# A change to a kernel

A Trainium2 kernel in raw Bass. Each change is traced through the code before it is run; then its result is given, and at the end why.

## The inputs

From the reference program:

~~~python
kernel_name = 'mk_hybrid_d4_jaxref_r8_7088c0'
~~~

The reference program's inputs, by name, type and shape:

~~~text
L0_attn_a_x: float32 [4, 512, 128]
L0_attn_a_c_attn_w: float32 [384, 128]
L0_attn_a_c_attn_b: float32 [384]
L0_attn_a_q2l_w: float32 [32, 8]
L0_attn_a_q2l_b: float32 [32]
L0_attn_a_kv2l_w: float32 [32, 8]
L0_attn_a_kv2l_b: float32 [32]
L0_attn_a_l2o_w: float32 [8, 32]
L0_attn_a_l2o_b: float32 [8]
L0_attn_a_wqk_w: float32 [32, 32]
L0_attn_a_wqk_b: float32 [32]
L0_attn_a_cproj_w: float32 [128, 128]
L0_attn_a_cproj_b: float32 [128]
L0_attn_b_w_qkv: float32 [384, 128]
L0_attn_b_w_fc: float32 [128, 128]
L0_attn_b_b_fc: float32 [128]
L0_attn_b_gamma: float32 [128]
L0_attn_b_beta: float32 [128]
L0_ffn_Wg: float32 [128, 8]
L0_ffn_W1: float32 [8, 128, 176]
L0_ffn_W2: float32 [8, 128, 176]
L0_ffn_W3: float32 [8, 176, 128]
L0_ffn_Ws1: float32 [128, 352]
L0_ffn_Ws2: float32 [128, 352]
L0_ffn_Ws3: float32 [352, 128]
L1_attn_a_norm_w: float32 [128]
L1_attn_a_a: float32 [16, 64, 64]
L1_attn_a_b: float32 [16, 8, 64]
L1_attn_a_c: float32 [16, 64, 8]
L1_attn_a_skip: float32 [16, 8]
L1_attn_a_w_out: float32 [128, 128]
L1_attn_a_b_out: float32 [128]
L1_attn_b_Wqkv: float32 [384, 128]
L1_attn_b_bqkv: float32 [384]
L1_attn_b_Wproj: float32 [128, 128]
L1_attn_b_bproj: float32 [128]
L1_attn_b_scale: float32 []
L1_ffn_router_weight: float32 [16, 128]
L1_ffn_e_bias: float32 [16]
L1_ffn_gate_w: float32 [16, 64, 128]
L1_ffn_up_w: float32 [16, 64, 128]
L1_ffn_down_w: float32 [16, 128, 64]
L1_ffn_sh_gate_w: float32 [128, 128]
L1_ffn_sh_up_w: float32 [128, 128]
L1_ffn_sh_down_w: float32 [128, 128]
L2_attn_a_in_proj_w: float32 [512, 128]
L2_attn_a_conv_w: float32 [256, 4]
L2_attn_a_conv_b: float32 [256]
L2_attn_a_x_proj_w: float32 [96, 256]
L2_attn_a_dt_proj_w: float32 [256, 64]
L2_attn_a_dt_proj_b: float32 [256]
L2_attn_a_A_log: float32 [256, 16]
L2_attn_a_D: float32 [256]
L2_attn_a_out_proj_w: float32 [128, 256]
L2_attn_b_in_proj_w: float32 [512, 128]
L2_attn_b_conv_w: float32 [256, 4]
L2_attn_b_conv_b: float32 [256]
L2_attn_b_x1_proj_w: float32 [40, 256]
L2_attn_b_dt1_proj_w: float32 [256, 8]
L2_attn_b_dt1_proj_b: float32 [256]
L2_attn_b_A1_log: float32 [256, 16]
L2_attn_b_D1: float32 [256]
L2_attn_b_x2_proj_w: float32 [40, 256]
L2_attn_b_dt2_proj_w: float32 [256, 8]
L2_attn_b_dt2_proj_b: float32 [256]
L2_attn_b_A2_log: float32 [256, 16]
L2_attn_b_D2: float32 [256]
L2_attn_b_out_proj_w: float32 [128, 256]
L2_ffn_w1_w: float32 [512, 128]
L2_ffn_w1_s: float32 [512]
L2_ffn_w2_w: float32 [512, 128]
L2_ffn_w2_s: float32 [512]
L2_ffn_h1_w: float32 [512, 512]
L2_ffn_h1_s: float32 [512]
L2_ffn_h2_w: float32 [512, 512]
L2_ffn_h2_s: float32 [512]
L2_ffn_w3_w: float32 [128, 512]
L2_ffn_w3_s: float32 [128]
L3_attn_a_Wq: float32 [256, 128]
L3_attn_a_Wk: float32 [256, 128]
L3_attn_a_Wv: float32 [256, 128]
L3_attn_a_Wo: float32 [128, 256]
L3_attn_b_Wk: float32 [128, 128]
L3_attn_b_Wv: float32 [128, 128]
L3_attn_b_Wr: float32 [128, 128]
L3_attn_b_Wo: float32 [128, 128]
L3_attn_b_time_decay: float32 [128]
L3_attn_b_time_first: float32 [128]
L3_ffn_phi_w: float32 [2048, 128]
L3_ffn_phi_b: float32 [2048]
L3_ffn_expert_w: float32 [64, 128, 128]
L3_ffn_expert_b: float32 [64, 128]
~~~

## The kernel

This version passes the check below. Parts that the changes do not touch are left out, as marked.

~~~python
from contextlib import ExitStack, contextmanager
import numpy as np
import concourse.bass as bass
from concourse import mybir
F32 = mybir.dt.float32
BF16 = mybir.dt.bfloat16
U32 = mybir.dt.uint32
ALU = mybir.AluOpType
ACT = mybir.ActivationFunctionType
AX = mybir.AxisListType
P = 128
BATCH, TIME = 4, 512
TOKENS = BATCH * TIME
CHUNK = 512
CHUNKS = TOKENS // CHUNK
TILES = TOKENS // P
QT = CHUNK // P
# ... lines 18 to 22 left out
        self.count = 0
@contextmanager
def stage(g, semaphores):
    nc = g.nc
    g.count += 1
    n = g.count
    with ExitStack() as ctx:
        def sb(name, shape, dtype=F32):
            return ctx.enter_context(nc.sbuf_tensor(f"{name}_{n}", shape, dtype))
        sems = [nc.alloc_semaphore(f"{name}_{n}") for name in semaphores.split()]
        yield sb, sems
        nc.clear_and_free_semaphores(sems)
        nc.all_engine_barrier()
def chunk(tensor, b):
    return tensor[:, bass.ds(b * CHUNK, CHUNK)]
def fixed(tensor, j):
    return tensor[:, j * CHUNK:(j + 1) * CHUNK]
def layernorm(g):
    nc, bank, x, y = g.nc, g.bank, g.resid, g.normed
    with stage(g, "table_there centred squared var_ready logged rstd_ready normed_ready") as (sb, sems):
        table_there, centred, squared, var_ready, logged, rstd_ready, normed_ready = sems
# ... lines 44 to 47 left out
            def _(pe):
                for j in range(CHUNKS):
                    nc.tensor.matmul(bank[j][:, :], g.centre, fixed(x, j), start=True, stop=True).then_inc(centred, 1)
                for j in range(CHUNKS):
                    pe.wait_ge(squared, j + 1)
                    nc.tensor.matmul(bank[4 + j][:, :], g.mean_of, fixed(sq, j), start=True, stop=True).then_inc(var_ready, 1)
            @block.vector
            def _(dve):
                for j in range(CHUNKS):
                    dve.wait_ge(rstd_ready, j + 1)
                    nc.vector.tensor_tensor(fixed(y, j), bank[j][:, :], fixed(rstd, j), ALU.mult).then_inc(normed_ready, 1)
# ... lines 59 to 70 left out
def latent_attention(g):
    nc, bank, w = g.nc, g.bank, g.w["l0a"]
    HEADS, HD, LAT, GROUPS, STEP = 16, 8, 32, 4, 4
# ... lines 74 to 78 left out
    MAXIMA = slice(96, 96 + 2 * STEP)
# ... lines 80 to 92 left out
        rest = sb("a_rest", [P, 2, CHUNK])
# ... lines 94 to 100 left out
        mx = sb("a_mx", [P, QT, 2 * STEP])
# ... lines 102 to 307 left out
            def _(pool):
                nc.gpsimd.memset(wide[:], 0.0).then_inc(cleared, 1)
                pool.wait_ge(cleared, 1)
                nc.gpsimd.memset(pvs[0:64, :, :], 0.0).then_inc(cleared, 1)
                pool.wait_ge(cleared, 2)
                nc.gpsimd.memset(pvs[64:P, :, :], 1.0).then_inc(cleared, 1)
                for half in range(2):
                    pool.wait_ge(cleared, 3 + half)
                    nc.gpsimd.memset(windows(half)[:, :, :, 64:64 + HD], 1.0).then_inc(cleared, 1)
# ... lines 317 to 389 left out
                def divide(half, n):
                    after(dve, y_half, n)
                    dve.wait_ge(half_kept, n + 1)
                    nc.vector.reciprocal(rd[:, :], pvs[64:P, half, :]).then_inc(recip_done, 1)
                    dve.wait_ge(recip_done, n + 1)
                    nc.vector.tensor_tensor(y[64 * half:64 * half + 64, :], pvs[0:64, half, :], rd[:, :], ALU.mult).then_inc(y_half, 1)
# ... lines 396 to 450 left out
    nc, bank = g.nc, g.bank
# ... lines 452 to 473 left out
            def _(act):
                act.wait_ge(logit_ready, 1)
                nc.scalar.activation(scores[:], bank[0][:, 0:TILES * experts].rearrange("p (t e) -> p t e", e=experts),
                                     router.squash).then_inc(score_kept, 1)
                router.scalar(nc, act, step)
                act.wait_ge(turned, 1)
                act.wait_ge(cleared, 2)
                nc.scalar.copy(g.rows[0:experts, :], spread).then_inc(hi_kept, 1)
            @block.gpsimd
            def _(pool):
                nc.gpsimd.memset(g.rows[:, :], 0.0).then_inc(cleared, 1)
                pool.wait_ge(cleared, 1)
                nc.gpsimd.memset(g.rows[96:97, :], 1.0).then_inc(cleared, 1)
# ... lines 487 to 499 left out
def chosen(nc, link, sb, g, name, values, pick, width):
    top = sb(f"{name}_top", [P, TILES, 8])
    at = sb(f"{name}_at", [P, TILES, 8], U32)
# ... lines 503 to 511 left out
    for k in range(pick):
        last = nc.vector.tensor_tensor(hot[k][:], g.iota[:, 0:width].unsqueeze(1).broadcast_to([P, TILES, width]),
# ... lines 514 to 517 left out
    count = [0]
# ... lines 519 to 532 left out
        top, (first, second) = chosen(nc, link, sb, self.g, "r_e", scores, 2, 8)
# ... lines 534 to 564 left out
        total = sb("r_total", [P, TILES])
# ... lines 566 to 577 left out
        _, (g1, g2) = chosen(nc, link, sb, self.g, "r_g", group, 2, 4)
# ... lines 579 to 582 left out
        _, hot = chosen(nc, link, sb, self.g, "r_e", biased, 4, 16)
# ... lines 584 to 592 left out
    nc, bank, w = g.nc, g.bank, g.w[router.pack]
# ... lines 594 to 629 left out
                def _(act):
                    with act.Fori(0, CHUNKS) as b:
                        for m in range(tiles):
                            act.wait_ge(gate_ready, b * tiles + m + 1)
                            if m >= 2:
                                act.wait_ge(product_done, b * tiles + m - 1)
                            nc.scalar.activation(gate[:, m % 2, :], bank[m % 2][:, :], ACT.Silu).then_inc(gated, 1)
# ... lines 637 to 658 left out
    nc, bank, w = g.nc, g.bank, g.w["l0b"]
# ... lines 660 to 668 left out
        mx = sb("p_mx", [P, QT])
        exp = sb("p_exp", [P, CHUNK])
        total = sb("p_total", [P, QT])
        inv = sb("p_inv", [P, QT])
# ... lines 673 to 751 left out
def recurrent_heads(g):
    nc, bank, w = g.nc, g.bank, g.w["l1a"]
    PAIRS, S, BLOCK = 8, 64, 8
    GROUP = PAIRS // 2
    WIDTH = GROUP * BATCH
    TURN = 2 * BLOCK
    TURNS, SPAN = TIME // TURN, 128
# ... lines 759 to 764 left out
        drive, summed, state, rest, last = (drive0, drive1), (summed0, summed1), (state0, state1), (rest0, rest1), (last0, last1)
        at = sb("h_at", [P, PAIRS * P])
        left = sb("h_left", [P, PAIRS * P])
# ... lines 768 to 770 left out
        xt = sb("h_xt", [P, TIME, BATCH])
# ... lines 772 to 859 left out
                def keep(blk, i):
                    for grp in range(2):
                        pool.wait_ge(state[grp], i * TURN + blk * BLOCK + BLOCK + 1)
                    nc.gpsimd.tensor_copy(hist[:, bass.ds(i * TURN + blk * BLOCK, BLOCK), :, :],
                                          ring[:, blk * BLOCK:(blk + 1) * BLOCK, :, 0, :]).then_inc(kept, 1)
# ... lines 865 to 927 left out
    nc, bank, w = g.nc, g.bank, g.w["l1b"]
# ... lines 929 to 955 left out
            def _(act):
                act.wait_ge(g.loaded["l1b"], 16)
                with act.Fori(0, CHUNKS) as b:
                    for i in range(2):
                        act.wait_ge(lowered, b * 2 + i + 1)
                        nc.scalar.activation(e[:, i, :], e[:, i, :], ACT.Exp).then_inc(exp_ready, 1)
                    act.wait_ge(proj_ready, b * 3 + 3)
                    nc.scalar.activation(v[:, :], bank[2][:, :], ACT.Identity, bias=w["bqkv"][:, 2:3]).then_inc(v_kept, 1)
# ... lines 964 to 1001 left out
    nc, bank, w = g.nc, g.bank, g.w["l2f"]
    HID = 4
    with stage(g, "gate_ready gated up_ready h_ready act_ready act_done out_ready resid_done") as (sb, sems):
        gate_ready, gated, up_ready, h_ready, act_ready, act_done, out_ready, resid_done = sems
# ... lines 1006 to 1068 left out
def selective_scan(g, pack, ranks):
    nc, bank, w = g.nc, g.bank, g.w[pack]
    N, TAPS, BR = 16, 4, len(ranks)
    ITEMS = 2 * N
    with stage(g, "decay_ready negated skip_ready cleared in_ready x_kept z_ready tap_done conv_done u_ready dt_ready bc_ready dt_kept "
# ... lines 1074 to 1094 left out
        zero = sb("s_zero", [P, CHUNK], BF16)
# ... lines 1096 to 1101 left out
        log, inv, pos = conv[:, 0, :, :], conv[:, 1, :, :], y
        halves = g.banks[0:2, 0:CHUNK]
        with nc.Block() as block:
# ... lines 1105 to 1162 left out
            def _(act):
# ... lines 1164 to 1167 left out
                with act.Fori(0, CHUNKS) as b:
# ... lines 1169 to 1178 left out
                    for r, rank in enumerate(ranks):
# ... lines 1180 to 1184 left out
                        for half in range(2):
                            act.wait_ge(delta_ready, turn * 2 + half + 1)
                            nc.scalar.activation(mag[:, half, :], bank[half][:, :], ACT.Abs,
                                                 bias=w[f"dtb{r}"][:, half:half + 1]).then_inc(abs_done, 1)
# ... lines 1189 to 1309 left out
def unit_attention(g):
    nc, bank, w = g.nc, g.bank, g.w["l3a"]
    HEADS, HD = 4, 64
    with stage(g, "x_kept proj_ready v_ready lowered exp_ready raised squared ss_ready rooted logged inv_ready unit_ready "
# ... lines 1314 to 1316 left out
        xb = sb("u_xb", [P, CHUNK])
# ... lines 1318 to 1325 left out
        with nc.Block() as block:
            @block.tensor
            def _(pe):
                pe.wait_ge(g.loaded["l3a"], 16)
                pe.wait_ge(ones_set, 1)
                with pe.Fori(0, CHUNKS) as b:
# ... lines 1332 to 1336 left out
                    for t in range(QT):
                        mm = nc.tensor.matmul(bank[4 + t // 2][:, t % 2 * 256:t % 2 * 256 + 256], xb[:, t * P:(t + 1) * P], w["wv"],
                                              start=True, stop=True)
                    mm.then_inc(v_ready, 1)
                    for m in range(4):
                        pe.wait_ge(squared, b * 4 + m + 1)
                        mm = nc.tensor.matmul(bank[m][:, :], g.same64, e[:, m, :], start=True, stop=True)
# ... lines 1344 to 1363 left out
                    for half in range(2):
                        mm = nc.tensor.matmul(bank[5][:, :], w["wo"][:, half * P:(half + 1) * P], y[:, half, :],
# ... lines 1366 to 1391 left out
            def _(pool):
                nc.gpsimd.memset(vw[:, :, :, HD:2 * HD], 1.0).then_inc(ones_set, 1)
            @block.vector
            def _(dve):
                nc.vector.memset(g.mark, 0.0).then_inc(resid_done, 1)
                def weigh(b, h):
                    dve.wait_ge(den_inv, b * HEADS + h + 1)
                    nc.vector.tensor_tensor(y[HD * (h % 2):HD * (h % 2) + HD, h // 2, :], bank[6 + h % 2][0:HD, :], rd[:, h % 2, :],
                                            ALU.mult).then_inc(y_ready, 1)
# ... lines 1401 to 1427 left out
def decayed_sum(g):
    nc, bank, w = g.nc, g.bank, g.w["l3b"]
    with stage(g, "rate_ready decay_ready bonus_ready filled spread first_set proj_ready k_kept gate_ready kv_ready scanned "
# ... lines 1431 to 1435 left out
        keep = sb("w_keep", [P, CHUNK])
# ... lines 1437 to 1441 left out
        with nc.Block() as block:
# ... lines 1443 to 1465 left out
            def _(dve):
                nc.vector.memset(keep[:, :], 1.0).then_inc(filled, 1)
                nc.vector.memset(s[:, 0:1], 0.0).then_inc(first_set, 1)
                nc.vector.memset(g.mark, 0.0).then_inc(resid_done, 1)
                dve.wait_ge(filled, 1)
                dve.wait_ge(decay_ready, 1)
                nc.vector.tensor_scalar(keep[:, :], keep[:, :], decay[:, :], None, ALU.mult).then_inc(spread, 1)
# ... lines 1473 to 1475 left out
                with dve.Fori(0, CHUNKS) as b:
# ... lines 1477 to 1480 left out
                    nc.vector.tensor_tensor_scan(s[:, 1:1 + CHUNK], keep[:, :], kv[:, :], 0.0, ALU.mult, ALU.add).then_inc(scanned, 1)
                    dve.wait_ge(scanned, b + 1)
                    nc.vector.scalar_tensor_tensor(out=y[:, :], in0=kv[:, :], scalar=bonus[:, :], in1=s[:, 0:CHUNK],
                                                   op0=ALU.mult, op1=ALU.add).then_inc(summed, 1)
                    dve.wait_ge(summed, b + 1)
                    dve.wait_ge(gate_ready, b + 1)
                    nc.vector.tensor_tensor(y[:, :], y[:, :], gate[:, :], ALU.mult).then_inc(y_ready, 1)
                    dve.wait_ge(out_ready, b + 1)
                    nc.vector.tensor_tensor(chunk(g.resid, b), chunk(g.resid, b), bank[3][:, :], ALU.add).then_inc(resid_done, 1)
def soft_experts(g):
    nc, bank, w = g.nc, g.bank, g.w["l3f"]
    SLOTS, EXPERTS, SLOT = 2048, 64, 32
    PARTS, STILES = SLOTS // CHUNK, SLOTS // P
# ... lines 1494 to 1596 stand in the diff
                        dve.wait_ge(hi_kept, c + 1)
                        nc.vector.tensor_tensor(left[:, at], w["phi_b"][:, at], bias[:, at], ALU.subtract).then_inc(rest, 1)
                        dve.wait_ge(rest, c + 1)
                        for r in (32, 64):
                            nc.vector.tensor_copy(bias[r:r + 32, at], left[r:r + 32, at]).then_inc(mid_kept, 1)
                        dve.wait_ge(mid_kept, 2 * c + 2)
# ... lines 1603 to 1638 stand in the diff
                        nc.tensor.matmul(bank[4 + j][:, :], g.mean_of, fixed(sq, j), start=True, stop=True).then_inc(var_ready, 1)
                    for j in range(PARTS):
                        pe.wait_ge(tanh_ready, j + 1)
                        for i in range(4 * j, 4 * j + 4):
                            at = slice(i % 4 * P, (i % 4 + 1) * P)
                            nc.tensor.matmul(bank[j][:, at], w["of_expert"][:, i * P:(i + 1) * P], w["expert_b"], start=True, stop=True)
                            for q in range(4):
                                n = 4 * i + q
                                mm = nc.tensor.matmul(bank[j][SLOT * q:SLOT * (q + 1), at], z[:, n * SLOT:(n + 1) * SLOT],
# ... lines 1648 to 1653 stand in the diff
                        act.wait_ge(centred, j + 1)
                        nc.scalar.activation(fixed(sq, j), fixed(z, j), ACT.Square).then_inc(squared, 1)
                    for j in range(PARTS):
                        act.wait_ge(var_ready, j + 1)
                        nc.scalar.activation(fixed(rstd, j), bank[4 + j][:, :], ACT.Ln, bias=g.eps5).then_inc(logged, 1)
                    for j in range(PARTS):
                        act.wait_ge(logged, j + 1)
                        nc.scalar.activation(fixed(rstd, j), fixed(rstd, j), ACT.Exp, scale=-0.5).then_inc(rstd_ready, 1)
                    for j in range(PARTS):
                        act.wait_ge(scaled, j + 1)
                        nc.scalar.activation(fixed(z, j), fixed(z, j), ACT.Tanh).then_inc(tanh_ready, 1)
                    for j in range(PARTS):
                        act.wait_ge(y_ready, j + 1)
                        nc.scalar.copy(yt[:, 4 * j:4 * j + 4, :].rearrange("p i h -> p (i h)"), bank[j][:, :]).then_inc(y_kept, 1)
# ... lines 1668 to 1674 stand in the diff
                    for j in range(PARTS):
# ... lines 1676 to 1839 stand in the diff
    return m.reshape(-1, P, m.shape[1]).transpose(1, 0, 2).reshape(P, -1)
def blocks(shape, places):
    out = np.zeros(shape, np.float32)
    for r, c, m in places:
        out[r:r + m.shape[0], c:c + m.shape[1]] = m
    return out
def constants():
    eye = np.eye(P, dtype=np.float32)
    k, q = np.meshgrid(np.arange(P), np.arange(P), indexing="ij")
    bf = {"ident": eye, "mask_qk": np.where(q > k, MASKED, 0.0), "mask_kq": np.where(k > q, MASKED, 0.0)}
# ... lines 1850 to 1860 left out
    bf["ones3"] = blocks((P, P), [(r, 0, np.ones((1, P))) for r in (0, 32, 64)])
    f = {"mean_of": np.full((P, P), 1.0 / P), "ident": eye, "ones": np.ones((P, P)),
         "causal": np.concatenate([k <= q, np.ones((P, CHUNK - P))], axis=1), "same8": (k // 8 == q // 8), "same64": (k // 64 == q // 64), "mod32": (k % 32 == q % 32),
# ... lines 1864 to 1869 left out
def rotary():
    inv = (1.0 / 10000.0 ** (np.arange(0, 32, 2, dtype=np.float32) / np.float32(32))).astype(np.float32)
# ... lines 1872 to 1962 left out
        def sb(name, shape, dtype=F32):
            return ctx.enter_context(nc.sbuf_tensor(name, shape, dtype))
        g.resid = sb("resid", [P, TOKENS])
        g.normed = sb("normed", [P, TOKENS])
        g.mark = sb("mark", [P, 1])[:, :]
        g.mark2 = sb("mark2", [P, 2])
        psum = ctx.enter_context(nc.psum_tensor("psum", [P, 8, CHUNK], F32))
        g.bank = [psum[:, i, :] for i in range(8)]
# ... lines 1971 to 1983 left out
        g.ident_bf, g.mask_qk, g.mask_kq, g.ones3 = (cbf[n] for n in ("ident", "mask_qk", "mask_kq", "ones3"))
# ... lines 1985 to 1996 left out
                def _(sp):
                    sp.dma_start(g.resid[:, :], args["x"]).then_inc(x_loaded, 16)
                    sp.dma_start(tensors["c32"], args["c32"]).then_inc(g.loaded["c32"], 16)
                    sp.dma_start(wide[:, :], args["cbf"]).then_inc(table_loaded, 16)
                    sp.wait_ge(x_loaded, 16)
                    sp.wait_ge(g.loaded["c32"], 16)
                @block.vector
                def _(dve):
                    dve.wait_ge(table_loaded, 16)
                    nc.vector.tensor_copy(bf[:, :], wide[:, :]).then_inc(table_cast, 1)
# ... lines 2007 to 2009 left out
                def _(sp):
                    for k in blocks:
                        sp.dma_start(tensors[k], args[k]).then_inc(g.loaded[k], 16)
# ... lines 2013 to 2015 left out
                def _(sp):
                    for k in blocks:
                        sp.wait_ge(g.loaded[k], 16)
# ... lines 2019 to 2021 left out
        for part, blocks in ((slice(0, 1), ("l0a", "l2a", "l3a")), (slice(1, 4), ("l0f", "l0b")),
                             (slice(4, 8), ("l1a", "l1f", "l1b")),
                             (slice(8, 12), ("l2f", "l2b")), (slice(12, 16), ("l3f", "l3b"))):
# ... lines 2025 to 2037 left out
            def _(sp):
                sp.dma_start(args["out"], g.resid[:, :]).then_inc(out_stored, 16)
                sp.wait_ge(out_stored, 16)
class Banks:
    def __init__(self, psum):
        self.psum = psum
# ... lines 2044 to 2075 left out
~~~

## The check

Each version is built for the chip and then run in the instruction-level simulator with its race detector on. The run must end, and the outputs must be finite and agree with the reference within bounds. A version can fail by a data race, a semaphore race, a deadlock, NaN or inf, wrong values, a read of memory that it has not written, or a refusal by the build. The simulator fills memory that was never written with NaN and refuses most reads of bytes that still belong to an earlier tile. The race detector takes semaphore waits and drains, with what follows from them, as order. Queue order serves between TensorE's matmuls and transposes, except in the row-tile case below; on another engine it does not order a compute instruction's write after an earlier compute instruction's read, whatever the distance. It also counts as data races, when nothing orders them, two engines on one PSUM bank and 32-partition quadrant, reads included; two matmuls from different row tiles of one tiling mode into one bank and quadrant; and two Pool instructions in which different Q7 cores both read or both write the same 16 partitions, the cores being counted from each operand's start partition. A wait on an engine's compute instruction covers its earlier compute instructions. Most reads of SBUF or PSUM bytes last written under another tensor's name are refused, padding included.

## Change 1, to the kernel above

~~~diff
--- before.py
+++ after.py
@@ -1494,103 +1494,155 @@
     PE_ = CHUNK // SLOT
     LOW, HIGH = -33000.0, 65000.0
     g.count += 1
+    spill = nc.dram_tensor(f"x_spill_{g.count}", (TILES, P, SLOTS), F32).ap()
     with ExitStack() as ctx:
         yt = ctx.enter_context(nc.sbuf_tensor(f"x_yt_{g.count}", [P, STILES, P], F32))
-        with stage(g, "cleared hi_kept rest mid_kept rest2 bias_set x_kept turned xt_kept logit_ready max_ready lowered exp_ready "
-                      "sum_ready inv_ready share_ready added") as (sb, sems):
-            (cleared, hi_kept, rest, mid_kept, rest2, bias_set, x_kept, turned, xt_kept, logit_ready, max_ready, lowered, exp_ready,
-             sum_ready, inv_ready, share_ready, added) = sems
-            zero = sb("x_zero", [P, CHUNK], BF16)
-            xb = sb("x_xb", [P, 2, CHUNK])
-            xt = sb("x_xt", [P, 2, QT, P])
+        with stage(g, "hi_kept rest mid_kept rest2 bias_set turned xt_kept logit_ready max_ready lowered raw_kept exp_ready "
+                      "sum_ready inv_ready share_ready added across_max across_low across_exp across_sum across_inv across_ready "
+                      "flipped flip_kept spilled") as (sb, sems):
+            (hi_kept, rest, mid_kept, rest2, bias_set, turned, xt_kept, logit_ready, max_ready, lowered, raw_kept, exp_ready,
+             sum_ready, inv_ready, share_ready, added, across_max, across_low, across_exp, across_sum, across_inv, across_ready,
+             flipped, flip_kept, spilled) = sems
+            xt = sb("x_xt", [P, TILES, P])
             bias = sb("x_bias", [96, SLOTS], BF16)
-            left = sb("x_left", [96, SLOTS])
-            share = sb("x_share", [P, 4, SLOTS])
-            mx = sb("x_mx", [P, 4, EXPERTS])
-            total = sb("x_total", [P, 4, EXPERTS])
-            TURN = 2 * QT
-            TURNS = TOKENS // P // TURN
-            def part(t, c):
-                return share[:, t % 4, c * CHUNK:(c + 1) * CHUNK]
+            share = sb("x_share", [P, 2, SLOTS])
+            raw = sb("x_raw", [P, 3, SLOTS])
+            flip = sb("x_flip", [P, 2, STILES, P])
+            mx = sb("x_mx", [P, 2, EXPERTS])
+            total = sb("x_total", [P, 2, EXPERTS])
+            mx2 = sb("x_mx2", [P, 2, SLOT])
+            total2 = sb("x_total2", [P, 2, SLOT])
+            left = raw[0:96, 0, :]
+            TURN = bank[7]
+            SUMS = 3
+            def part(n, c):
+                return share[:, n % 2, c * CHUNK:(c + 1) * CHUNK]
             def by_expert(x):
                 return x.rearrange("p (n s) -> p n s", s=SLOT)
+            def by_slot(x):
+                return x.rearrange("p (n s) -> p s n", s=SLOT)
+            def logit(n, c):
+                return bank[(n * PARTS + c) % 3]
             with nc.Block() as block:
                 @block.tensor
                 def _(pe):
                     pe.wait_ge(g.loaded["l3f"], 16)
-                    pe.wait_ge(cleared, 3)
-                    def add_tile(t, n):
-                        pe.wait_ge(share_ready, n + 3)
-                        for c in range(PARTS):
-                            mm = nc.tensor.matmul(bank[4 + c][:, :], xt[:, t // QT % 2, t % QT, :], part(t, c), start=False, stop=True,
-                                                  skip_group_check=True)
-                        mm.then_inc(added, 1)
-                    for c in range(PARTS):
-                        nc.tensor.matmul(bank[4 + c][:, :], g.ident_bf, zero[:, :], start=True, stop=True)
+                    def logits(n, c):
+                        i = n * PARTS + c
+                        if i >= 3:
+                            pe.wait_ge(lowered, i - 2)
+                            pe.wait_ge(raw_kept, i - 2)
+                        nc.tensor.matmul(logit(n, c), g.ones3[0:96, :], bias[:, c * CHUNK:(c + 1) * CHUNK], start=True, stop=False)
+                        nc.tensor.matmul(logit(n, c), g.normed[:, n * P:(n + 1) * P], w["phi"][:, c * CHUNK:(c + 1) * CHUNK],
+                                         start=False, stop=True).then_inc(logit_ready, 1)
+                    def add_tile(n, c):
+                        if not 0 <= n < TILES:
+                            return
+                        pe.wait_ge(share_ready, n + 1)
+                        pe.wait_ge(xt_kept, n // QT + 1)
+                        nc.tensor.matmul(bank[SUMS + c], xt[:, n, :], part(n, c), start=(n == 0), stop=(n == TILES - 1),
+                                         skip_group_check=True).then_inc(added, 1)
+                    def flip_part(n, q):
+                        if not 0 <= n < TILES:
+                            return
+                        pe.wait_ge(across_ready, n + 1)
+                        pe.wait_ge(xt_kept, CHUNKS)
+                        if n or q:
+                            pe.wait_ge(flip_kept, n * PARTS + q)
+                        for k in range(QT):
+                            at = (q * QT + k) * P
+                            mm = nc.tensor.transpose(TURN[:, k * P:(k + 1) * P], raw[:, n % 3, at:at + P], g.ident)
+                        mm.then_inc(flipped, 1)
+                    for q in range(CHUNKS):
+                        if q:
+                            pe.wait_ge(xt_kept, q)
+                        for k in range(QT):
+                            at = (q * QT + k) * P
+                            mm = nc.tensor.transpose(TURN[:, k * P:(k + 1) * P], g.normed[:, at:at + P], g.ident)
+                        mm.then_inc(turned, 1)
                     pe.wait_ge(bias_set, PARTS)
-                    with pe.Fori(0, TURNS) as i:
-                        for t in range(TURN):
-                            n = i * TURN + t
-                            half = t // QT
-                            if t % QT == 0:
-                                pe.wait_ge(x_kept, i * 2 + half + 1)
-                            if t % QT == 1:
-                                pe.wait_ge(xt_kept, i * 2 + half + 1)
-                            for c in range(PARTS):
-                                pe.wait_ge(lowered, n * PARTS + c + 1)
-                                nc.tensor.matmul(bank[c][:, :], g.ones3[0:96, :], bias[:, c * CHUNK:(c + 1) * CHUNK],
-                                                 start=True, stop=False)
-                                nc.tensor.matmul(bank[c][:, :], xb[:, half, t % QT * P:(t % QT + 1) * P],
-                                                 w["phi"][:, c * CHUNK:(c + 1) * CHUNK], start=False, stop=True).then_inc(logit_ready, 1)
-                            add_tile((t - 2) % TURN, n - 2)
-                            if t % QT == 0:
-                                pe.wait_ge(lowered, n * PARTS + PARTS + 1)
-                                for q in range(QT):
-                                    mm = nc.tensor.transpose(bank[0][:, q * P:(q + 1) * P], xb[:, half, q * P:(q + 1) * P], g.ident)
-                                mm.then_inc(turned, 1)
-                    for t in (TURN - 2, TURN - 1):
-                        add_tile(t, TOKENS // P - TURN + t)
+                    for n in range(TILES + 2):
+                        if n < TILES:
+                            for c in range(3):
+                                logits(n, c)
+                        flip_part(n - 2, 0)
+                        if n < TILES:
+                            logits(n, 3)
+                        flip_part(n - 2, 1)
+                        add_tile(n - 1, 0)
+                        flip_part(n - 2, 2)
+                        add_tile(n - 1, 1)
+                        flip_part(n - 2, 3)
+                        add_tile(n - 1, 2)
+                        add_tile(n - 1, 3)
                 @block.scalar
                 def _(act):
-                    nc.scalar.copy(xb[:, 0, :], fixed(g.normed, 0)).then_inc(x_kept, 1)
-                    act.wait_ge(cleared, 3)
-                    with act.Fori(0, TURNS) as i:
-                        for t in range(TURN):
-                            half = t // QT
-                            for c in range(PARTS):
-                                act.wait_ge(lowered, (i * TURN + t) * PARTS + PARTS + c + 1)
-                                nc.scalar.activation(part(t, c), part(t, c), ACT.Exp).then_inc(exp_ready, 1)
-                                if t % QT == 0 and c == 0:
-                                    act.wait_ge(turned, i * 2 + half + 1)
-                                    nc.scalar.copy(xt[:, half, :, :].rearrange("p t c -> p (t c)"), bank[0][:, :]).then_inc(xt_kept, 1)
-                            if t % QT == 1:
-                                nc.scalar.copy(xb[:, 1 - half, :], chunk(g.normed, (i * 2 + half + 1) & (CHUNKS - 1))).then_inc(x_kept, 1)
+                    def keep(n, c):
+                        i = n * PARTS + c
+                        act.wait_ge(logit_ready, i + 1)
+                        if n >= 3 and c == 0:
+                            act.wait_ge(flipped, (n - 2) * PARTS)
+                        if n == 0:
+                            act.wait_ge(bias_set, PARTS)
+                        nc.scalar.copy(raw[:, n % 3, c * CHUNK:(c + 1) * CHUNK], logit(n, c)).then_inc(raw_kept, 1)
+                    def raise_e(n, c):
+                        act.wait_ge(lowered, n * PARTS + c + 1)
+                        nc.scalar.activation(part(n, c), part(n, c), ACT.Exp).then_inc(exp_ready, 1)
+                    def raise_across(n):
+                        if not 0 <= n < TILES:
+                            return
+                        act.wait_ge(across_low, n + 1)
+                        nc.scalar.activation(raw[:, n % 3, :], raw[:, n % 3, :], ACT.Exp).then_inc(across_exp, 1)
+                    def keep_flip(n, q):
+                        if not 0 <= n < TILES:
+                            return
+                        act.wait_ge(flipped, n * PARTS + q + 1)
+                        if n >= 2:
+                            act.wait_ge(spilled, (n - 1) * 16)
+                        nc.scalar.copy(flip[:, n % 2, q * QT:(q + 1) * QT, :].rearrange("p i t -> p (i t)"), TURN).then_inc(flip_kept, 1)
+                    for q in range(CHUNKS):
+                        act.wait_ge(turned, q + 1)
+                        nc.scalar.copy(xt[:, q * QT:(q + 1) * QT, :].rearrange("p t c -> p (t c)"), TURN).then_inc(xt_kept, 1)
+                    for n in range(TILES + 2):
+                        if n < TILES:
+                            keep(n, 0)
+                            keep(n, 1)
+                            raise_e(n, 0)
+                        raise_across(n - 1)
+                        if n < TILES:
+                            keep(n, 2)
+                            raise_e(n, 1)
+                        keep_flip(n - 2, 0)
+                        if n < TILES:
+                            keep(n, 3)
+                            raise_e(n, 2)
+                        keep_flip(n - 2, 1)
+                        if n < TILES:
+                            raise_e(n, 3)
+                        keep_flip(n - 2, 2)
+                        keep_flip(n - 2, 3)
                 @block.gpsimd
                 def _(pool):
-                    nc.gpsimd.memset(zero[:, :], 0.0).then_inc(cleared, 1)
-                    nc.gpsimd.memset(xt[:, 1, QT - 2:QT, :], 0.0).then_inc(cleared, 1)
-                    nc.gpsimd.memset(share[:, 2:4, :], 1.0).then_inc(cleared, 1)
-                    def divide(t, n):
-                        pool.wait_ge(inv_ready, n + 2)
-                        pool.wait_ge(exp_ready, n * PARTS + 2 * PARTS)
-                        e = by_expert(share[:, t % 4, :])
-                        nc.gpsimd.tensor_tensor(e, e, total[:, t % 4, :].unsqueeze(2).broadcast_to([P, EXPERTS, SLOT]),
-                                                ALU.mult).then_inc(share_ready, 1)
-                    pool.wait_ge(cleared, 3)
-                    with pool.Fori(0, TURNS) as i:
-                        for t in range(TURN):
-                            divide((t - 1) % TURN, i * TURN + t - 1)
-                    divide(TURN - 1, TOKENS // P - 1)
+                    def over_slots(x):
+                        return x.unsqueeze(2).broadcast_to([P, EXPERTS, SLOT])
+                    def over_experts(x):
+                        return x.unsqueeze(1).broadcast_to([P, EXPERTS, SLOT])
+                    for n in range(TILES + 1):
+                        if n < TILES:
+                            e = by_expert(raw[:, n % 3, :])
+                            pool.wait_ge(across_max, n + 1)
+                            nc.gpsimd.tensor_tensor(e, e, over_experts(mx2[:, n % 2, :]), ALU.subtract).then_inc(across_low, 1)
+                        if n >= 1:
+                            e = by_expert(raw[:, (n - 1) % 3, :])
+                            pool.wait_ge(across_inv, n)
+                            nc.gpsimd.tensor_tensor(e, e, over_experts(total2[:, (n - 1) % 2, :]), ALU.mult).then_inc(across_ready, 1)
+                        if n < TILES:
+                            e = by_expert(share[:, n % 2, :])
+                            pool.wait_ge(inv_ready, n + 1)
+                            nc.gpsimd.tensor_tensor(e, e, over_slots(total[:, n % 2, :]), ALU.mult).then_inc(share_ready, 1)
                 @block.vector
                 def _(dve):
                     dve.wait_ge(g.loaded["l3f"], 16)
-                    nc.vector.memset(g.mark, 0.0).then_inc(lowered, PARTS)
-                    dve.wait_ge(lowered, PARTS)
-                    nc.vector.memset(g.mark, 0.0).then_inc(exp_ready, PARTS)
-                    dve.wait_ge(exp_ready, PARTS)
-                    nc.vector.memset(g.mark, 0.0).then_inc(added, 2)
-                    dve.wait_ge(added, 2)
-                    nc.vector.memset(g.mark, 0.0).then_inc(share_ready, 1)
                     for c in range(PARTS):
                         at = slice(c * CHUNK, (c + 1) * CHUNK)
                         nc.vector.tensor_copy(bias[:, at], w["phi_b"][:, at]).then_inc(hi_kept, 1)
@@ -1603,36 +1655,64 @@
                         nc.vector.tensor_tensor(left[64:96, at], left[64:96, at], bias[64:96, at], ALU.subtract).then_inc(rest2, 1)
                         dve.wait_ge(rest2, c + 1)
                         nc.vector.tensor_copy(bias[64:96, at], left[64:96, at]).then_inc(bias_set, 1)
-                    def total_of(t, n):
-                        dve.wait_ge(exp_ready, n * PARTS + 2 * PARTS)
-                        nc.vector.tensor_reduce(total[:, t % 4, :], by_expert(share[:, t % 4, :]), AX.X, ALU.add).then_inc(sum_ready, 1)
-                        dve.wait_ge(sum_ready, n + 2)
-                        nc.vector.reciprocal(total[:, t % 4, :], total[:, t % 4, :]).then_inc(inv_ready, 1)
-                    dve.wait_ge(cleared, 3)
-                    with dve.Fori(0, TURNS) as i:
-                        for t in range(TURN):
-                            n = i * TURN + t
+                    def lower(n, c):
+                        i = n * PARTS + c
+                        m = mx[:, n % 2, c * PE_:(c + 1) * PE_]
+                        dve.wait_ge(logit_ready, i + 1)
+                        nc.vector.tensor_reduce(m, by_expert(logit(n, c)), AX.X, ALU.max).then_inc(max_ready, 1)
+                        if n >= 2 and c == 0:
+                            dve.wait_ge(added, (n - 1) * PARTS)
+                        dve.wait_ge(max_ready, i + 1)
+                        nc.vector.tensor_tensor(by_expert(part(n, c)), by_expert(logit(n, c)),
+                                                m.unsqueeze(2).broadcast_to([P, PE_, SLOT]), ALU.subtract).then_inc(lowered, 1)
+                    def sum_across(n):
+                        dve.wait_ge(across_exp, n + 1)
+                        if n >= 2:
+                            dve.wait_ge(across_ready, n - 1)
+                        nc.vector.tensor_reduce(total2[:, n % 2, :], by_slot(raw[:, n % 3, :]), AX.X, ALU.add).then_inc(across_sum, 1)
+                        dve.wait_ge(across_sum, n + 1)
+                        nc.vector.reciprocal(total2[:, n % 2, :], total2[:, n % 2, :]).then_inc(across_inv, 1)
+                    for n in range(TILES + 1):
+                        if n < TILES:
                             for c in range(PARTS):
-                                m = mx[:, t % 4, c * PE_:(c + 1) * PE_]
-                                dve.wait_ge(logit_ready, n * PARTS + c + 1)
-                                nc.vector.tensor_reduce(m, by_expert(bank[c][:, :]), AX.X, ALU.max).then_inc(max_ready, 1)
-                                if c == 0:
-                                    dve.wait_ge(added, n + 1)
-                                dve.wait_ge(max_ready, n * PARTS + c + 1)
-                                nc.vector.tensor_tensor(by_expert(part(t, c)), by_expert(bank[c][:, :]),
-                                                        m.unsqueeze(2).broadcast_to([P, PE_, SLOT]), ALU.subtract).then_inc(lowered, 1)
-                            total_of((t - 1) % TURN, n - 1)
-                    total_of(TURN - 1, TOKENS // P - 1)
-        with stage(g, "bounded mean_ready centred squared var_ready logged rstd_ready scaled tanh_ready y_ready y_kept") as (sb, sems):
-            bounded, mean_ready, centred, squared, var_ready, logged, rstd_ready, scaled, tanh_ready, y_ready, y_kept = sems
+                                lower(n, c)
+                            dve.wait_ge(raw_kept, (n + 1) * PARTS)
+                            if n >= 2:
+                                dve.wait_ge(across_low, n - 1)
+                            nc.vector.tensor_reduce(mx2[:, n % 2, :], by_slot(raw[:, n % 3, :]), AX.X, ALU.max).then_inc(across_max, 1)
+                        if n >= 1:
+                            sum_across(n - 1)
+                        if n < TILES:
+                            dve.wait_ge(exp_ready, (n + 1) * PARTS)
+                            if n >= 2:
+                                dve.wait_ge(share_ready, n - 1)
+                            nc.vector.tensor_reduce(total[:, n % 2, :], by_expert(share[:, n % 2, :]), AX.X, ALU.add).then_inc(sum_ready, 1)
+                            dve.wait_ge(sum_ready, n + 1)
+                            nc.vector.reciprocal(total[:, n % 2, :], total[:, n % 2, :]).then_inc(inv_ready, 1)
+                @block.sync
+                def _(sp):
+                    for n in range(TILES):
+                        sp.wait_ge(flip_kept, (n + 1) * PARTS)
+                        sp.dma_start(spill[n], flip[:, n % 2, :, :].rearrange("p i t -> p (i t)")).then_inc(spilled, 16)
+                    sp.wait_ge(spilled, TILES * 16)
+        with stage(g, "bounded mean_ready centred squared var_ready logged rstd_ready scaled tanh_ready y_ready y_kept "
+                      "fetched0 fetched1 fetched2 weighed resid_done") as (sb, sems):
+            (bounded, mean_ready, centred, squared, var_ready, logged, rstd_ready, scaled, tanh_ready, y_ready, y_kept,
+             fetched0, fetched1, fetched2, weighed, resid_done) = sems
+            UNIT, RING = 2, 3
+            UNITS = TILES // UNIT
+            WIDTH = UNIT * P
+            fetched = (fetched0, fetched1, fetched2)
             z = sb("x_z", [P, SLOTS])
             sq = sb("x_sq", [P, SLOTS])
             rstd = sb("x_rstd", [P, SLOTS])
+            flat = sb("x_flat", [P, RING, UNIT, STILES, P])
+            SUMS = 3
             with nc.Block() as block:
                 @block.tensor
                 def _(pe):
                     for j in range(PARTS):
-                        pe.wait_ge(bounded, j + 1)
+                        pe.wait_ge(bounded, PARTS)
                         nc.tensor.matmul(bank[j][:, :], g.mean_of, fixed(z, j), start=True, stop=True).then_inc(mean_ready, 1)
                     for j in range(PARTS):
                         pe.wait_ge(squared, j + 1)
@@ -1648,6 +1728,17 @@
                                                       w["expert_w"][:, n * P:(n + 1) * P], start=False, stop=True,
                                                       skip_group_check=True)
                         mm.then_inc(y_ready, 1)
+                    pe.wait_ge(logged, PARTS)
+                    for u in range(UNITS):
+                        pe.wait_ge(fetched[u % RING], (u // RING + 1) * 16)
+                        if u >= 4:
+                            pe.wait_ge(resid_done, u - 3)
+                        for i in range(STILES):
+                            if u == 0 and i % 4 == 0:
+                                pe.wait_ge(y_kept, i // 4 + 1)
+                            mm = nc.tensor.matmul(bank[4 + u % 4][:, 0:WIDTH], yt[:, i, :], flat[:, u % RING, :, i, :],
+                                                  start=(i == 0), stop=(i == STILES - 1))
+                        mm.then_inc(weighed, 1)
                 @block.scalar
                 def _(act):
                     for j in range(PARTS):
@@ -1668,7 +1759,7 @@
                 @block.vector
                 def _(dve):
                     for j in range(PARTS):
-                        nc.vector.tensor_scalar(fixed(z, j), bank[4 + j][:, :], LOW, HIGH, ALU.max, ALU.min).then_inc(bounded, 1)
+                        nc.vector.tensor_scalar(fixed(z, j), bank[SUMS + j][:, :], LOW, HIGH, ALU.max, ALU.min).then_inc(bounded, 1)
                     for j in range(PARTS):
                         dve.wait_ge(mean_ready, j + 1)
                         nc.vector.tensor_tensor(fixed(z, j), fixed(z, j), bank[j][:, :], ALU.subtract).then_inc(centred, 1)
@@ -1676,164 +1767,17 @@
                         dve.wait_ge(rstd_ready, j + 1)
                         dve.wait_ge(centred, j + 1)
                         nc.vector.tensor_tensor(fixed(z, j), fixed(z, j), fixed(rstd, j), ALU.mult).then_inc(scaled, 1)
-        with stage(g, "logit_ready kept max_step quarter_kept quarter_max max_spread low_dve low_pool exp_ready partial sum_ready "
-                      "inv_ready share_dve share_pool weighed resid_done") as (sb, sems):
-            (logit_ready, kept, max_step, quarter_kept, quarter_max, max_spread, low_dve, low_pool, exp_ready, partial, sum_ready,
-             inv_ready, share_dve, share_pool, weighed, resid_done) = sems
-            lt = sb("x_lt", [P, 2, STILES, CHUNK])
-            top = sb("x_top", [P, CHUNK])
-            side = sb("x_side", [SLOT, 3, CHUNK])
-            inv = sb("x_inv", [P, CHUNK])
-            acc = sb("x_acc", [P, CHUNK])
-            on_pool = [i for i in range(STILES) if i % 4 == 3]
-            on_dve = [i for i in range(STILES) if i % 4 != 3]
-            ADDED = 12
-            AHEAD = STILES // 2
-            def tile(b, i):
-                if isinstance(b, int):
-                    return lt[:, b % 2, i, :]
-                return lt[:, bass.ds(b & 1, 1), i, :].rearrange("p o t -> p (o t)")
-            def wait_for(eng, i, b, by_dve, by_pool):
-                if i in on_pool:
-                    eng.wait_ge(by_pool, b * len(on_pool) + on_pool.index(i) + 1)
-                else:
-                    eng.wait_ge(by_dve, b * len(on_dve) + on_dve.index(i) + 1)
-            with nc.Block() as block:
-                @block.tensor
-                def _(pe):
-                    def logits(b, i):
-                        if not (isinstance(b, int) and b == 0 and i < 4):
-                            pe.wait_ge(kept, b * STILES + i - 3)
-                        nc.tensor.matmul(bank[i % 4][:, :], w["phi"][:, i * P:(i + 1) * P], chunk(g.normed, b),
-                                         start=True, stop=True).then_inc(logit_ready, 1)
-                    def weigh(b, i):
-                        wait_for(pe, i, b, share_dve, share_pool)
-                        if i == 0 and not (isinstance(b, int) and b == 0):
-                            pe.wait_ge(resid_done, b)
-                        nc.tensor.matmul(bank[5][:, :], yt[:, i, :], tile(b, i), start=(i == 0),
-                                         stop=(i == STILES - 1)).then_inc(weighed, 1)
-                    def sums(b):
-                        for i in range(ADDED, STILES):
-                            pe.wait_ge(exp_ready, b * STILES + i + 1)
-                            if i == ADDED and not (isinstance(b, int) and b == 0):
-                                pe.wait_ge(inv_ready, b)
-                            nc.tensor.matmul(bank[4][:, :], g.mod32, tile(b, i), start=(i == ADDED), stop=False)
-                        pe.wait_ge(partial, b * (ADDED - 1) + ADDED - 1)
-                        nc.tensor.matmul(bank[4][:, :], g.mod32, acc[:, :], start=False, stop=True).then_inc(sum_ready, 1)
-                    for b in range(2):
-                        for i in range(STILES):
-                            logits(b, i)
-                    sums(0)
-                    with pe.Fori(1, CHUNKS - 1) as b:
-                        for i in range(STILES):
-                            weigh(b - 1, i)
-                            logits(b + 1, i)
-                        sums(b)
-                    for i in range(STILES):
-                        weigh(CHUNKS - 2, i)
-                    sums(CHUNKS - 1)
-                    for i in range(STILES):
-                        weigh(CHUNKS - 1, i)
-                @block.scalar
-                def _(act):
-                    def keep(b, i):
-                        act.wait_ge(logit_ready, b * STILES + i + 1)
-                        if not (isinstance(b, int) and b < 2):
-                            act.wait_ge(weighed, (b - 2) * STILES + i + 1)
-                        nc.scalar.activation(tile(b, i), bank[i % 4][:, :], ACT.Identity, bias=w["phi_bc"][:, i:i + 1]).then_inc(kept, 1)
-                    def raise_e(b, i):
-                        wait_for(act, i, b, low_dve, low_pool)
-                        nc.scalar.activation(tile(b, i), tile(b, i), ACT.Exp).then_inc(exp_ready, 1)
-                    def mixed(b):
-                        for i in range(AHEAD):
-                            keep(b + 1, i)
-                        for i in range(AHEAD):
-                            raise_e(b, i)
-                            keep(b + 1, AHEAD + i)
-                        for i in range(AHEAD, STILES):
-                            raise_e(b, i)
-                    for i in range(STILES):
-                        keep(0, i)
-                    mixed(0)
-                    with act.Fori(1, CHUNKS - 1) as b:
-                        mixed(b)
-                    for i in range(STILES):
-                        raise_e(CHUNKS - 1, i)
-                @block.gpsimd
-                def _(pool):
-                    def lower_and_add(b):
-                        pool.wait_ge(max_spread, b * 4 + 4)
-                        for i in on_pool:
-                            nc.gpsimd.tensor_tensor(tile(b, i), tile(b, i), top[:, :], ALU.subtract).then_inc(low_pool, 1)
-                        for i in range(1, ADDED):
-                            pool.wait_ge(exp_ready, b * STILES + i + 1)
-                            if i > 1:
-                                pool.wait_ge(partial, b * (ADDED - 1) + i - 1)
-                            elif not (isinstance(b, int) and b == 0):
-                                pool.wait_ge(sum_ready, b)
-                            nc.gpsimd.tensor_tensor(acc[:, :], tile(b, 0) if i == 1 else acc[:, :], tile(b, i), ALU.add).then_inc(partial, 1)
-                    def divide(b):
-                        pool.wait_ge(inv_ready, b + 1)
-                        for i in on_pool:
-                            nc.gpsimd.tensor_tensor(tile(b, i), tile(b, i), inv[:, :], ALU.mult).then_inc(share_pool, 1)
-                    lower_and_add(0)
-                    for b in range(1, CHUNKS):
-                        divide(b - 1)
-                        lower_and_add(b)
-                    divide(CHUNKS - 1)
-                @block.vector
-                def _(dve):
-                    steps = STILES - 1
-                    def maximum(b):
-                        if not (isinstance(b, int) and b == 0):
-                            dve.wait_ge(low_pool, b * len(on_pool))
-                            dve.wait_ge(low_dve, b * len(on_dve))
-                        for i in range(1, STILES):
-                            dve.wait_ge(kept, b * STILES + i + 1)
-                            if i >= 2:
-                                dve.wait_ge(max_step, b * steps + i - 1)
-                            nc.vector.tensor_tensor(top[:, :], tile(b, 0) if i == 1 else top[:, :], tile(b, i), ALU.max).then_inc(max_step, 1)
-                        dve.wait_ge(max_step, b * steps + steps)
-                        for q in range(3):
-                            nc.vector.tensor_copy(side[:, q, :], top[SLOT * (q + 1):SLOT * (q + 2), :]).then_inc(quarter_kept, 1)
-                        for q in range(3):
-                            dve.wait_ge(quarter_kept, b * 3 + q + 1)
-                            if q >= 1:
-                                dve.wait_ge(quarter_max, b * 3 + q)
-                            nc.vector.tensor_tensor(side[:, 0, :], top[0:SLOT, :] if q == 0 else side[:, 0, :], side[:, q, :],
-                                                    ALU.max).then_inc(quarter_max, 1)
-                        dve.wait_ge(quarter_max, b * 3 + 3)
-                        for q in range(4):
-                            nc.vector.tensor_copy(top[SLOT * q:SLOT * (q + 1), :], side[:, 0, :]).then_inc(max_spread, 1)
-                    def lower(b):
-                        dve.wait_ge(max_spread, b * 4 + 4)
-                        for i in on_dve:
-                            nc.vector.tensor_tensor(tile(b, i), tile(b, i), top[:, :], ALU.subtract).then_inc(low_dve, 1)
-                    def divide(b):
-                        dve.wait_ge(sum_ready, b + 1)
-                        if not (isinstance(b, int) and b == 0):
-                            dve.wait_ge(share_pool, b * len(on_pool))
-                            dve.wait_ge(share_dve, b * len(on_dve))
-                        nc.vector.reciprocal(inv[:, :], bank[4][:, :]).then_inc(inv_ready, 1)
-                        dve.wait_ge(inv_ready, b + 1)
-                        for i in on_dve:
-                            nc.vector.tensor_tensor(tile(b, i), tile(b, i), inv[:, :], ALU.mult).then_inc(share_dve, 1)
-                    def add(b):
-                        dve.wait_ge(weighed, b * STILES + STILES)
-                        nc.vector.tensor_tensor(chunk(g.resid, b), chunk(g.resid, b), bank[5][:, :], ALU.add).then_inc(resid_done, 1)
-                    maximum(0)
-                    lower(0)
-                    maximum(1)
-                    with dve.Fori(1, CHUNKS - 1) as b:
-                        divide(b - 1)
-                        lower(b)
-                        maximum(b + 1)
-                        add(b - 1)
-                    divide(CHUNKS - 2)
-                    lower(CHUNKS - 1)
-                    add(CHUNKS - 2)
-                    divide(CHUNKS - 1)
-                    add(CHUNKS - 1)
+                    for u in range(UNITS):
+                        dve.wait_ge(weighed, u + 1)
+                        at = slice(u * WIDTH, (u + 1) * WIDTH)
+                        nc.vector.tensor_tensor(g.resid[:, at], g.resid[:, at], bank[4 + u % 4][:, 0:WIDTH], ALU.add).then_inc(resid_done, 1)
+                @block.sync
+                def _(sp):
+                    for u in range(UNITS):
+                        if u >= RING:
+                            sp.wait_ge(weighed, u - RING + 1)
+                        sp.dma_start(flat[:, u % RING].rearrange("p u i t -> p u (i t)"),
+                                     spill[u * UNIT:(u + 1) * UNIT].rearrange("u p f -> p u f")).then_inc(fetched[u % RING], 16)
 def columns(v):
     return v.reshape(-1, P).T
 def beside(m):
~~~

### Trace

1. The hunks, in order.
 - Setup: adds a DRAM tensor `spill` (16 × 128 × 2048). The first stage gets a new semaphore list; `zero`, `xb` and `cleared` go. `raw` (3 slots), `flip`, `mx2` and `total2` come, and `left` becomes `raw[0:96, 0, :]`. Logits rotate over banks 0 to 2, sums move to banks 3 to 6, `TURN` is bank 7.
 - Tensor queue: loops unrolled, with `logits`, `add_tile` and `flip_part`; sums now start with `start=(n == 0)`.
 - Scalar queue: new `keep` (logit to `raw`), `raise_across` and `keep_flip`.
 - Pool queue: subtract and multiply on `raw`, multiply on `share`.
 - Vector queue: `lower`, maximum across experts, `sum_across`, share totals; the priming memsets go.
 - Sync queue: spills `flip` to DRAM.
 - Second stage: `bounded` reads `SUMS + j`; `flat` is fetched in a ring of 3, weighed into banks 4 to 7 and added to `resid`.
 - The third stage is removed.

2. Space. New first stage: `xt` 8 KiB, `bias` 4, `share` 16, `raw` 24, `flip` 16, small ones about 1.5, so about 69.5 KiB. Second stage: 24 KiB plus `flat` at 3·2·16·128·4 = 48 KiB, so 72 KiB. The removed stage held `lt` 64, `side` 6, and `top`, `inv`, `acc` 2 each, 76 KiB. All sit beside the same `yt`, so the peak does not grow.

3. `left` in `raw` slot 0. Could `keep(0, 0)` overwrite it too early? The Vector engine's last read of `left` increments `bias_set`, and `keep` at n == 0 has `act.wait_ge(bias_set, PARTS)`. That closes it.

4. Transposes into `TURN`. Chunk q waits `xt_kept` q, so bank 7 is drained before it is rewritten. The first `flip_part(0, 0)` waits `xt_kept` 4; later parts wait `flip_kept` at n·4 + q. Bank 7 alternates cleanly between TensorE and ScalarE.

5. Logit banks, refill side. Part i = 4n + c goes to bank i % 3. For i = 3 the Tensor queue waits `lowered` ≥ 1 and `raw_kept` ≥ 1, so both readers of bank 0 are done. For i = 6 it waits 4 and 4; for i = 63, 61 and 61. Refill is ordered after both readers.

6. Logit banks, reader side. How are those two readers ordered with each other? The Scalar reader:
 `act.wait_ge(logit_ready, i + 1)` then `nc.scalar.copy(raw[...], logit(n, c)).then_inc(raw_kept, 1)`.
 The Vector reader:
 `dve.wait_ge(logit_ready, i + 1)` then `nc.vector.tensor_reduce(m, by_expert(logit(n, c)), AX.X, ALU.max)`, followed by the `tensor_tensor` that reads the same bank and increments `lowered`.
 At i = 0 both wait for `logit_ready` 1 and both read bank 0 on all 128 partitions. Scalar also waits `bias_set` 4, which Vector sets before it reaches `lower`, so it orders nothing after that. Vector waits on `raw_kept` only after all four `lower` calls of the tile. Scalar waits on `lowered` only in `raise_e(n, c)`, which follows `keep(n, c)`.

7. Is there an indirect edge for i = 0? Before its first read Vector waits for `l3f`, its own bias semaphores and `logit_ready` 1. Before `keep(0, 0)` Scalar waits for `turned` 1 to 4, `logit_ready` 1 and `bias_set` 4. Neither set includes the other's read. So Scalar's read of bank 0 and Vector's two reads are unordered.
 A middle part, i = 33 (n = 8, c = 1, bank 0): `keep(8, 1)` follows `keep(8, 0)` with only `logit_ready` 34 added, and `lower(8, 1)` again has just `logit_ready` 34 and `max_ready`. The last, i = 63 (n = 15, c = 3, bank 0): Scalar has passed `raise_e(15, 1)`, which needs `lowered` 62, and still nothing names part 63.

8. Does read against read count? The Trainium skill's PSUM page states that ScalarE and VectorE on one bank and quadrant at once raise `PSUM_COLLISION`, read with read included, with wrong data in the readers. The check counts two engines on one bank and quadrant, reads included. The previous code had only Vector read the logit banks; its one Scalar read of bank 0, the transpose copy, had its own `lowered` and `xt_kept` waits around it. The new `keep` brings a second reader.

9. Deadlock first? At n = 0, `logits(0, 3)` needs parts 0 drained by both engines; Scalar orders `keep` 0, 1, `raise_e` 0, and Vector runs `lower` 0 to 3 without needing Scalar beyond the bank refill. At n = 2, `lower(2, 0)` needs `added` 4, and PE issues `add_tile(0, 0..3)` at n = 1. `keep(3, 0)` needs `flipped` 4, issued by PE at n = 2. At n = 16, 17 on the Tensor queue only flips and sums drain. No cycle appears.

10. Reuse of `raw`. `keep(3, ·)` rewrites slot 0 after `flipped` 4, which follows `across_ready` 1, then `across_inv` 1 and the earlier readers. Closed by `act.wait_ge(flipped, (n - 2) * PARTS)`.

11. `spilled`. The Sync queue can issue spill 1 without waiting for spill 0 to land. `keep_flip(2, 0)` waits `spilled` 16 after Scalar has finished flip 1, so both DMAs may be in flight. The DMA page warns that two in-flight DMAs on one semaphore can fill a count together, so 16 need not mean spill 0 landed. This is a second fault, of the semaphore kind, met only when n = 4 on Scalar's loop.

12. Second stage. `mean` into bank 3 now waits `bounded` 4, after bank 3's read. The weighing banks 4 to 7 wait `logged` 4, and u = 4 waits `resid_done` 1. Each ring slot has its own semaphore, and refill waits `weighed` u − 2. These hold. The multi-dimensional moving operand `flat[:, u % RING, :, i, :]` covers 2 × 128 = 256 columns, matching `0:WIDTH` in count; nothing printed shows a refusal.

13. Weighing. The Scalar and Vector reads of one logit bank are unordered from the first part onward, on every schedule. The `spilled` ambiguity comes later. The forecast is a data race, a PSUM bank conflict on bank 0 between `keep(0, 0)` and `lower(0, 0)`.

Verdict before the run: it fails with a data race (chance of passing: 4 in 100).

### Result

The version failed with a data race.

~~~text
PsumBankConflict: PSUM bank conflict (core 0): Activation READ(psum) and the earlier DVE READ(psum) both use PSUM bank 0, partitions 0-31, and nothing orders them: the earlier instruction is DVE instruction #5730 and engine Activation is only synchronized with DVE instructions through #5729.
Prior Instruction I-13428 : DVE TensorReduce wait:S[logit_ready_38]>=1 out=[dt.float32@x_mx_38_set:[[128, 128], [1, 16]]] in=[dt.float32@psum_set:[[4096, 128], [32, 16], [1, 32]]] op=AluOpType.max axis=AxisListType.X  update:S[max_ready_38]++1
Current Instruction I-12799 : ACT TensorCopy wait:S[bias_set_38]>=4 out=[dt.float32@x_raw_38_set:[[6144, 128], [1, 512]]] in=[dt.float32@psum_set:[[4096, 128], [1, 512]]]  update:S[raw_kept_38]++1
~~~

## Trying a fix

Steps 6 and 7 already found this fault: `keep(0, 0)`, the Activation copy waiting `bias_set_38` at 4, and `lower(0, 0)`'s DVE maximum, #5730, read bank 0 unordered; synchronization reaches only #5729. `keep` needs `lowered` i + 1. Step 11's shared `spilled` count needs serial spills too.

~~~diff
--- before.py
+++ after.py
@@ -1581,4 +1581,5 @@
                         i = n * PARTS + c
                         act.wait_ge(logit_ready, i + 1)
+                        act.wait_ge(lowered, i + 1)
                         if n >= 3 and c == 0:
                             act.wait_ge(flipped, (n - 2) * PARTS)
@@ -1694,4 +1695,6 @@
                     for n in range(TILES):
                         sp.wait_ge(flip_kept, (n + 1) * PARTS)
+                        if n:
+                            sp.wait_ge(spilled, n * 16)
                         sp.dma_start(spill[n], flip[:, n % 2, :, :].rearrange("p i t -> p (i t)")).then_inc(spilled, 16)
                     sp.wait_ge(spilled, TILES * 16)
~~~

`lowered` i + 1 follows both Vector reads of part i, and refill still waits for `raw_kept`, so every logit bank passes from Vector to Scalar to TensorE. No `lower` needs its own part's `keep`, so no cycle appears. Spill n now starts after spill n - 1 has landed, so each `spilled` wait counts only finished DMAs. The remaining risk is a later fault in the combining stage or in the values, which the early stop hid. Chance of passing: 80 in 100.

The patched version passed the check.

The pass bears out the forecast: `lowered` i + 1 cures the bank conflict by real order between the two readers. The spill wait ran in the same patch and was not tested alone, so the run does not show that the old `spilled` count would have failed. The spill wait gives up the overlap of consecutive spills; the change's own work stays. The spills did not have to be serial: one semaphore for each slot of `flip` would also keep the counts apart. The patched version was not run on a chip.

## Why change 1 failed

The deciding rule, that two engines on one PSUM bank and quadrant conflict even when both read, is in the check and on the Trainium skill's PSUM page. Before the change only Vector read the first stage's logits, and Scalar's transpose copy of bank 0 came between waits on `turned` and `xt_kept`. A chip would be harmed whenever the reads overlap: that page reports `PSUM_COLLISION`, with readers mostly getting wrong data.

The trace in hindsight. The forecast was right, and steps 6 and 7 decided it.

Step 8 is false in "only Vector read the logit banks" and "its one Scalar read of bank 0": the removed third stage's `keep` read `bank[i % 4]`, bank 0 included, on Scalar, and the second stage copies `bank[j]` there too.

Step 11 is false in "met only when n = 4": `keep_flip(n - 2, 0)` waits on `spilled` for tiles 2 to 15, trips 4 to 17.

The second fault of step 11 was not reached in the first run. In the patched version `sp.wait_ge(spilled, n * 16)` holds each spill until the earlier ones have landed, so an increment that Scalar's wait did not count is ordered after those it counted.

To carry over. When a change brings a second engine to a PSUM bank and 32-partition quadrant, even only to read, look for waits or drains that order the two engines' accesses, directly or through a chain. A shared producer semaphore and a refill that waits for both do not by themselves order the reads.
